# A change to a kernel

A Trainium2 kernel in raw Bass. Each change is traced through the code before it is run; then its result is given, and at the end why.

## The inputs

From the reference program:

~~~python
kernel_name = 'mk_prb_d1_jaxref_r2_6b548a'
_drawn_inputs = setup_inputs
def setup_inputs(seed: int=0):
    np.random.seed(seed)
    _w = jnp.asarray
    def _L0_attn_setup():
        import jax, jax.numpy as jnp
        import numpy as np
        N, B, C = (144, 64, 512)
        H = 16
        P_PER_TASK = 4
        NUM_TASKS = 7
        def _prompt_mask(n, p, num_tasks, dtype):
            P = (num_tasks + 1) * p
            r = jnp.arange(n)[:, None]
            c = jnp.arange(n)[None, :]
            blocked = (c < P) & ~((r < P) & (r >= c // p * p))
            return jnp.where(blocked, -jnp.inf, 0.0).astype(dtype)
        key = jax.random.key(seed)
        k1, k2, k3 = jax.random.split(key, 3)
        x = jax.random.normal(k1, (N, B, C), dtype=jnp.float32)
        Wqkv = jax.random.normal(k2, (3 * C, C), dtype=jnp.float32) * 0.02
        bqkv = jnp.zeros((3 * C,), dtype=jnp.float32)
        Wproj = jax.random.normal(k3, (C, C), dtype=jnp.float32) * 0.02
        bproj = jnp.zeros((C,), dtype=jnp.float32)
        return {'x': x, 'Wqkv': Wqkv, 'bqkv': bqkv, 'Wproj': Wproj, 'bproj': bproj}
    _L0_attn_in = _L0_attn_setup()
    def _L0_ffn_setup():
        import jax, jax.numpy as jnp
        import numpy as np
        FP8_MAX = 448.0
        SCALE = 1.0
        _FP8_DTYPE = getattr(jnp, 'float8_e4m3fn', jnp.float16)
        def quantize_e4m3(t, scale):
            return jnp.clip(t / scale, -FP8_MAX, FP8_MAX).astype(_FP8_DTYPE)
        key = jax.random.key(seed)
        kx, kw = jax.random.split(key)
        B, N, C, F = (8, 2048, 512, 512)
        x = jax.random.normal(kx, (B, N, C), dtype=jnp.float32)
        weight = jax.random.normal(kw, (F, C), dtype=jnp.float32) * 0.02
        bias = jnp.zeros((F,), dtype=jnp.float32)
        return {'x': x, 'weight': weight, 'bias': bias}
    _L0_ffn_in = _L0_ffn_setup()
    _d = {'L0_attn_x': _L0_attn_in['x'], 'L0_attn_Wqkv': _L0_attn_in['Wqkv'], 'L0_attn_bqkv': _L0_attn_in['bqkv'], 'L0_attn_Wproj': _L0_attn_in['Wproj'], 'L0_attn_bproj': _L0_attn_in['bproj'], 'L0_ffn_weight': _L0_ffn_in['weight'], 'L0_ffn_bias': _L0_ffn_in['bias']}
    _x0 = _d['L0_attn_x']
    _d['L0_attn_x'] = jax.random.normal(jax.random.fold_in(jax.random.key(seed), 1), (8, 2048, 512), dtype=_x0.dtype)
    del _x0
    return _d
def setup_inputs(seed=0):
    import zlib
    import numpy as np
    out = dict(_drawn_inputs(seed))
    spreads = {'L0_attn_bqkv': (0.0, 0.1), 'L0_attn_bproj': (0.0, 0.1), 'L0_ffn_bias': (0.0, 0.1)}
    factors = {}
    for name, (base, spread) in spreads.items():
        noise = np.random.default_rng([zlib.crc32(name.encode()), seed]).standard_normal(out[name].shape)
        drawn = base * np.exp(spread * noise) if base else spread * noise
        out[name] = jnp.asarray(drawn.astype(out[name].dtype))
    for name, factor in factors.items():
        out[name] = (out[name] * factor).astype(out[name].dtype)
    return out
~~~

## The kernel

This version passes the check below. Parts that the changes do not touch are left out, as marked.

~~~python
from contextlib import ExitStack
import concourse.bass as bass
from concourse import mybir
F32 = mybir.dt.float32
F16 = mybir.dt.float16
BF16 = mybir.dt.bfloat16
FP8 = mybir.dt.float8e4
I32 = mybir.dt.int32
ALU = mybir.AluOpType
ACT = mybir.ActivationFunctionType
AX_X = mybir.AxisListType.X
AX_XY = mybir.AxisListType.XY
P = 128
N = 8
B = 2048
C = 512
H = 16
D = C // H
KC = C // P
QKV = 3 * C
EPS = 1e-5
PROMPT = 4
TILES = N * B // P
PAIR = 2 * N
QUAD = 4 * C
# ... lines 26 to 28 left out
L_STATS, L_CENTRE, L_NORM, L_KV, L_Q, L_FIRST, L_QK, L_SHIFT, L_SOFT, L_PV, L_SUM, L_RES, L_SPLIT, L_LIN, L_PROJ = \
    1, 2, 3, 4, 5, 7, 8, 9, 10, 11, 12, 12, 13, 14, 15
XT, OT, PRODS = 4, 2, 4
def units_before(n):
    g, r = n // N, n % N
    return UNITS * g + r + max(0, r - 4)
def keys_of(n):
    return PROMPT if n % N < PROMPT else N
def key_units(n):
    return [(units_before(n) + q, 4 * q) for q in range(1 if n % N < PROMPT else 2)]
def heavy_count(i, n):
    return i * N + (n // N) * 4 + max(0, n % N - 3)
def last_unit(n):
    return units_before(n + 1) - 1
def tile_count(i, n):
    return i * PAIR + (n + 1)
def ring_count(i, n, size):
    return i * (PAIR // size) + n // size + 1
def unit_count(i, u):
    return i * (2 * UNITS) + (u + 1)
def after(eng, sem, count):
# ... lines 50 to 64 stand in the diff
    return not isinstance(i, int) or 0 <= i * PAIR + j - lag < TILES
def at(i, j, first_slot):
    return isinstance(i, int) and (i, j) == (0, first_slot)
def run_slots(eng, slot):
    for j in range(PAIR):
        slot(0, j)
    for i in range(1, TILES // PAIR):
        for j in range(PAIR):
# ... lines 73 to 75 left out
def attention_and_fp8_linear(nc, x, Wqkv, bqkv, Wproj, bproj, Wffn, bffn, out):
    x_v = x.rearrange("n (i two b) c -> n i two b c", two=2, b=P)
    out_v = out.rearrange("n (i two b) c -> n i two b c", two=2, b=P)
    with ExitStack() as ctx:
# ... lines 80 to 83 left out
        def sem(name):
            return ctx.enter_context(nc.semaphore(name))
# ... lines 86 to 117 left out
        xT = sb("xT", [P, XT, 2 * KC, P], F16)
        xT8 = sb("xT8", [P, PAIR, KC // 2, P], F16)
        kv = sb("kv", [P, 2 * 2 * N * C], F32)
        k_all = kv[:, 0:2 * N * C].rearrange("p (g m c) -> p g m c", g=2, m=N)
        v_all = kv[:, 2 * N * C:4 * N * C].rearrange("p (g c m) -> p g c m", g=2, m=N)
# ... lines 123 to 131 left out
        probs = sb("probs", [P, 2, H, N], F32)
        prod_pv = sb("prod_pv", [P, PRODS, QUAD], F32)
        o_nat = sb("o_nat", [P, 2, C], F32)
        o16 = sb("o16", [P, 2, 2 * C], F16)
        oT = sb("oT", [P, OT, 2 * KC, P], F16)
# ... lines 137 to 194 left out
        xT_moved = [sem(f"xT_moved{k}") for k in range(XT)]
        xT8_moved = [sem(f"xT8_moved{k}") for k in range(2)]
        oT_moved = [sem(f"oT_moved{k}") for k in range(OT)]
# ... lines 198 to 209 left out
        k_kept, v_kept, lin_rounded = (sem(n) for n in ("k_kept", "v_kept", "lin_rounded"))
# ... lines 211 to 215 left out
        shifted_ready = sem("shifted_ready")
        exps_ready = sem("exps_ready")
        sum_ready = sem("sum_ready")
# ... lines 219 to 224 stand in the diff
        proj_summed = sem("proj_summed")
        proj_scaled = sem("proj_scaled")
        y_ready = sem("y_ready")
        o_turned_sum, late_hi_ready, o_rest_ready, late_lo_ready, minus_ident_ready = (
            sem(n) for n in ("o_turned_sum", "late_hi_ready", "o_rest_ready", "late_lo_ready", "minus_ident_ready"))
        late_shifted, late_p_ready, late_pv_multiplied, late_o_lo_ready, late_y_ready = (
            sem(n) for n in ("late_shifted", "late_p_ready", "late_pv_multiplied", "late_o_lo_ready", "late_y_ready"))
        def late_bank(t):
            return {0: proj_ps, 1: q_ps[0], 2: q_ps[1], 3: q_ps[2]}[(late_turn(t) - 1) % 4] if t >= FIRST_LATE else proj_ps
# ... lines 234 to 240 stand in the diff
            if t >= TILES - 2:
                at = (0, 2 * N * C)[TILES - 1 - t] + q * QUAD
# ... lines 243 to 249 stand in the diff
        KEYS, VALUES, QUERIES, PROJ = range(4)
        w_loaded = (wk_loaded, wv_loaded, wq_loaded, wproj_loaded)
        PART_BANKS = (lin_ps, proj_ps, v_ps, q_ps[0], q_ps[1], q_ps[2], lin_ps, proj_ps,
# ... lines 253 to 255 left out
        TOP_BANKS = (q_ps[3], q_ps[3], lin_ps)
# ... lines 257 to 271 left out
        def _(sp):
# ... lines 273 to 285 left out
            def slot(i, j):
# ... lines 287 to 304 left out
                if live(i, j, L_NORM):
# ... lines 306 to 316 left out
                    sp.dma_start_transpose(xT[:, n % XT, :, :], x16[:, n % 2, :]).then_inc(xT_moved[n % XT], 16)
# ... lines 318 to 335 left out
            def ending():
                sp.wait_ge(x_lo_ready, TILES)
                for t in range(LATE_XS, TILES):
                    sp.dma_start(xn[:, t % 4, :], x_v[t % N, t // PAIR, (t // N) % 2]).then_inc(x_loaded[t % 4], 16)
                def load_residual(t):
                    sp.wait_ge(y_stored[t % 4], 16 * (ring_count(0, t, 4) - 1))
                    sp.dma_start(xs[:, t % 4, :], x_v[t % N, t // PAIR, (t // N) % 2]).then_inc(res_loaded[t % 4], 16)
                def store(t):
                    if t >= FIRST_LATE:
                        sp.wait_ge(late_y_ready, late_turn(t))
# ... lines 346 to 365 stand in the diff
            for k in range(4):
                sp.wait_ge(y_stored[k], 16 * (TILES // 4))
        @block.gpsimd
        def _(pool):
# ... lines 370 to 377 left out
            def split_into_rows(b, rows):
# ... lines 379 to 381 left out
                nc.gpsimd.tensor_tensor(bias_rest, b, hi, ALU.subtract).then_inc(bias_steps, 1)
# ... lines 383 to 385 left out
                nc.gpsimd.tensor_tensor(bias_rest, bias_rest, mid, ALU.subtract).then_inc(bias_steps, 1)
# ... lines 387 to 396 left out
            def scale_out_biases():
                pool.wait_ge(scales_ready, 3)
                pool.wait_ge(out_biases_loaded, 32)
                nc.gpsimd.tensor_tensor(bo_all, bo_all, bffn_all, ALU.add).then_inc(bias_steps, 1)
                pool.wait_ge(bias_steps, 1)
                nc.gpsimd.tensor_scalar(bo_all, bo_all, out_unscale[:, 0:1], 1.0, ALU.mult,
# ... lines 403 to 409 stand in the diff
            def shift(i, n):
                keys = keys_of(n)
                after(pool, max_ready, tile_count(i, n))
                after(pool, exps_ready, tile_count(i, n - 2))
                nc.gpsimd.tensor_tensor(shifted[:, n % 2, :, 0:keys], scores[:, n % 2, :, 0:keys],
                                        row_max[:, n % 2, :].unsqueeze(2).broadcast_to([P, H, keys]),
                                        ALU.subtract).then_inc(shifted_ready, 1)
            def low_half_of_o(i, n):
                after(pool, o_hi_ready, tile_count(i, n))
                nc.gpsimd.tensor_tensor(o16[:, n % 2, C:2 * C], o_nat[:, n % 2, :], o16[:, n % 2, 0:C],
                                        ALU.subtract).then_inc(o_lo_ready, 1)
            def first_key(i, n):
                after(pool, q_copied, heavy_count(i, n))
                after(pool, k_kept, tile_count(i, N * (n // N)))
                after(pool, qk_reduced, unit_count(i, units_before(n - 1)))
                nc.gpsimd.tensor_tensor(prod_qk[:, 0, :], q_first[:, :], k_all[:, (n // N) % 2, 0, :],
                                        ALU.mult).then_inc(first_key_multiplied, 1)
            def add_residual(i, n):
                after(pool, proj_scaled, tile_count(i, n))
                after(pool, res_loaded[n % 4], 16 * ring_count(i, n, 4))
                nc.gpsimd.tensor_tensor(xs[:, n % 4, :], xs[:, n % 4, :], projected[:, :],
                                        ALU.add).then_inc(y_ready, 1)
            def products(i, n, u, m0):
# ... lines 433 to 438 stand in the diff
                nc.gpsimd.tensor_tensor(o, v, p, ALU.mult).then_inc(pv_multiplied, 1)
            def slot(i, j):
                if at(i, j, L_KV):
                    scale_bias(k_bias, bk_loaded, KEYS, k_bias_ready)
                if at(i, j, L_KV + 1):
                    scale_bias(q_bias, bq_loaded, QUERIES, q_bias_ready)
                if at(i, j, 7):
                    scale_out_biases()
                if at(i, j, 9):
# ... lines 448 to 465 left out
                if live(i, j, L_NORM):
                    n = j - L_NORM
                    after(pool, x_hi_q_ready, tile_count(i, n))
                    nc.gpsimd.tensor_tensor(x16[:, n % 2, C:2 * C], xn[:, n % 4, :], x16[:, n % 2, 0:C],
                                            ALU.subtract).then_inc(x_lo_ready, 1)
# ... lines 471 to 478 left out
            def late_products(t, q):
                u = units_before(t) + q
                v = v_all[:, (t // N) % 2, :, 4 * q:4 * q + 4].rearrange("p (h d) m -> p h d m", d=D)
                p = probs[:, t % 2, :, 4 * q:4 * q + 4].unsqueeze(2).broadcast_to([P, H, D, 4])
                o = late_products_place(t, q).rearrange("p (h d m) -> p h d m", d=D, m=4)
                pool.wait_ge(probs_ready, t + 1)
                pool.wait_ge(v_kept, TILES)
                if t >= TILES - 2:
                    pool.wait_ge(qk_multiplied, units_before(TILES - N))
                    pool.wait_ge(first_key_multiplied, heavy_count(0, TILES - N - 1))
                    pool.wait_ge(pv_multiplied, units_before(TILES - N))
                elif u - PRODS < units_before(SUMMED[0]):
                    pool.wait_ge(pv_summed, u - PRODS + 1)
                else:
                    pool.wait_ge(o_turned_sum, u - PRODS - units_before(SUMMED[0]) + 1)
                nc.gpsimd.tensor_tensor(o, v, p, ALU.mult).then_inc(pv_multiplied, 1)
            def ending():
# ... lines 496 to 509 left out
                probabilities(0, t, N)
                late_products(t, 0)
                shift(0, t + 2)
                late_products(t, 1)
                t = TILES - 3
                probabilities(0, t, PROMPT)
                late_products(t, 0)
                t = TILES - 2
# ... lines 518 to 526 stand in the diff
        def _(act):
            def high_parts(first, last):
                for w in range(first, last):
                    hi, _, c, col, what = part_place(w)
                    act.wait_ge(scales_ready, SCALE_OF[what] + 1)
                    act.wait_ge(w_transposed, w + 1)
                    nc.scalar.activation(hi[:, c, col:col + 512], PART_BANKS[w][:, :], ACT.Copy,
# ... lines 534 to 539 stand in the diff
                    act.wait_ge(q_bias_ready, 1)
                    act.wait_ge(banks_opened, 2)
                nc.scalar.activation(q_ps[n % 4][:, :], q_bias[:, :], ACT.Copy).then_inc(q_preset, 1)
            def slot(i, j):
                if at(i, j, L_KV):
# ... lines 545 to 553 left out
                if live(i, j, L_SOFT):
# ... lines 555 to 558 left out
                    nc.scalar.activation(exps[:, n % 4, :, 0:keys], shifted[:, n % 2, :, 0:keys], ACT.Exp,
                                         scale=exp_scale[:, 0:1]).then_inc(exps_ready, 1)
                if live(i, j, L_FIRST) and keys_of(j - L_FIRST) == N:
# ... lines 562 to 564 left out
                    nc.scalar.activation(q_first[:, :], q_ps[n % 4][:, :], ACT.Copy).then_inc(q_copied, 1)
                if live(i, j, L_Q):
                    preset_q(i, j - L_Q)
                if live(i, j, L_CENTRE):
# ... lines 569 to 572 left out
                    nc.scalar.activation(var_eps[:, :], mean_var[:, r, 1:2], ACT.Copy, bias=EPS).then_inc(var_ready, 1)
                    after(act, centred_ready, tile_count(i, n - 1))
                    nc.scalar.activation(minus_mean[:, :], mean_var[:, r, 0:1], ACT.Copy,
                                         scale=-1.0).then_inc(minus_mean_ready, 1)
                if live(i, j, L_SPLIT):
# ... lines 578 to 581 left out
                    nc.scalar.activation(o16[:, n % 2, 0:C], o_nat[:, n % 2, :], ACT.Copy).then_inc(o_hi_ready, 1)
                if live(i, j, L_NORM):
# ... lines 584 to 586 left out
                    nc.scalar.activation(xn[:, n % 4, :], xn[:, n % 4, :], ACT.Copy,
                                         scale=rstd[:, n % 2, :]).then_inc(xn_ready, 1)
# ... lines 589 to 601 left out
                if live(i, j, L_PROJ):
# ... lines 603 to 605 left out
                    nc.scalar.activation(projected[:, :], proj_ps[:, :], ACT.Copy,
                                         scale=out_scale[:, 0:1]).then_inc(proj_scaled, 1)
                if live(i, j, L_LIN):
# ... lines 609 to 611 left out
                    nc.scalar.activation(linear16[:, :], lin_ps[:, :], ACT.Copy).then_inc(lin_rounded, 1)
                    if at(i, j, L_LIN):
                        act.wait_ge(v_bias_projected, 1)
                        act.wait_ge(out_bias_summed, 1)
                    after(act, lin_rounded, tile_count(i, n))
# ... lines 617 to 622 stand in the diff
                    after(act, k_summed, tile_count(i, n))
                    after(act, qk_multiplied, unit_count(i, UNITS * (g - 1) - 1))
                    nc.scalar.activation(k_all[:, g % 2, n % N, :], k_ps[:, :], ACT.Copy).then_inc(k_kept, 1)
# ... lines 626 to 631 stand in the diff
                    n = j - L_KV
                    g = n // N
                    after(act, v_summed, tile_count(i, n))
                    after(act, pv_multiplied, unit_count(i, UNITS * (g - 1) - 1))
                    nc.scalar.activation(v_all[:, g % 2, :, n % N], v_ps[:, :], ACT.Copy).then_inc(v_kept, 1)
            def exponentials(t, shifted_sem, count):
                keys = keys_of(t)
                act.wait_ge(shifted_sem, count)
                act.wait_ge(probs_ready, t - 4 + 1)
                nc.scalar.activation(exps[:, t % 4, :, 0:keys], shifted[:, t % 2, :, 0:keys], ACT.Exp,
                                     scale=exp_scale[:, 0:1]).then_inc(exps_ready, 1)
            def copy_query(t):
# ... lines 644 to 653 stand in the diff
                nc.scalar.activation(projected[:, :], proj_ps[:, :], ACT.Copy,
                                     scale=out_scale[:, 0:1]).then_inc(proj_scaled, 1)
            def round_linear(t):
                act.wait_ge(lin_summed, turn(t))
                act.wait_ge(proj_preset, turn(t) - 1)
                nc.scalar.activation(linear16[:, :], lin_ps[:, :], ACT.Copy).then_inc(lin_rounded, 1)
            def preset_late(t):
                act.wait_ge(lin_rounded, turn(t))
                if t <= FIRST_LATE:
                    act.wait_ge(proj_scaled, t)
                elif late_turn(t) <= 4:
                    act.wait_ge(qk_multiplied, units_before(TILES - 4 + late_turn(t) - 1))
                else:
                    act.wait_ge(late_y_ready, late_turn(t) - 4)
                nc.scalar.activation(late_bank(t)[:, :], linear16[:, :], ACT.Copy,
                                     scale=out_unscale[:, 0:1]).then_inc(proj_preset, 1)
            def high_of_turned(t):
                act.wait_ge(o_turned_sum, summed_turn(t))
                act.wait_ge(q_summed, TILES)
                if t - XT in SUMMED:
                    act.wait_ge(proj_summed, turn(t - XT))
                nc.scalar.activation(late_oT(t)[:, 0:KC, :].rearrange("p c b -> p (c b)"), sum_bank(t)[:, :],
                                     ACT.Copy).then_inc(late_hi_ready, 1)
            def low_of_turned(t):
                act.wait_ge(o_rest_ready, summed_turn(t))
                nc.scalar.activation(late_oT(t)[:, KC:2 * KC, :].rearrange("p c b -> p (c b)"), sum_bank(t)[:, :],
                                     ACT.Copy).then_inc(late_lo_ready, 1)
            def ending():
# ... lines 682 to 688 stand in the diff
                scale_projected(t - 10)
                preset_late(t - 9)
                high_of_turned(t - 7)
                exponentials(t - 4, shifted_ready, t - 3)
                round_linear(t - 8)
                scale_projected(t - 9)
                preset_late(t - 8)
                low_of_turned(t - 7)
                copy_query(t - 1)
                high_of_turned(t - 6)
                round_linear(t - 7)
                preset_late(t - 7)
                exponentials(t - 3, shifted_ready, t - 2)
                low_of_turned(t - 6)
# ... lines 703 to 728 stand in the diff
        def _(pe):
            def turn_parts(first, last):
                for w in range(first, last):
# ... lines 732 to 762 left out
            def split_products(acc, t, w_hi, w_lo, col, first=True):
                parts = [(c, w, c) for c in range(KC) for w in (w_hi, w_lo)] + [(KC + c, w_hi, c) for c in range(KC)]
                for k, (tc, w, c) in enumerate(parts):
                    last = nc.tensor.matmul(acc[:, :], t[:, tc, :], w[:, c, col:col + 512],
# ... lines 767 to 774 left out
            def slot(i, j):
# ... lines 776 to 790 left out
                if live(i, j, L_PROJ):
# ... lines 792 to 797 left out
                    split_products(proj_ps, oT[:, n % OT, :, :], wproj_hi, wproj_lo, 0, first=False).then_inc(proj_summed, 1)
                if live(i, j, L_LIN) and not live(i, j, L_PROJ):
                    wait_for_lin(i, j)
                if live(i, j, L_LIN):
                    n = j - L_LIN
                    x8_pairs = xT8[:, n % PAIR, :, :].bitcast(FP8).rearrange("p j (t e) -> p j t e", e=2)
                    for c in range(KC):
                        last = nc.tensor.matmul(lin_ps[:, :], x8_pairs[:, c // 2, :, c % 2], wffn_q[:, c, :],
                                                start=c == 0, stop=c == KC - 1)
                    last.then_inc(lin_summed, 1)
                if live(i, j, L_KV):
# ... lines 809 to 812 left out
                    split_products(k_ps, t, wqkv_hi, wqkv_lo, C, first=False).then_inc(k_summed, 1)
# ... lines 814 to 823 left out
                if live(i, j, L_Q):
                    n = j - L_Q
                    after(pe, q_preset, tile_count(i, n))
                    split_products(q_ps[n % 4], xT[:, n % XT, :, :], wqkv_hi, wqkv_lo, 0,
                                   first=False).then_inc(q_summed, 1)
                if at(i, j, L_Q):
                    turn_tops(2)
                    spread_scale(2)
            def late_linear(t):
                pe.wait_ge(xT8_moved[t % 2], 16 * ring_count(0, t, 2))
                pe.wait_ge(lin_rounded, turn(t) - 1)
                x8_pairs = xT8[:, t % PAIR, :, :].bitcast(FP8).rearrange("p j (t e) -> p j t e", e=2)
                for c in range(KC):
                    last = nc.tensor.matmul(lin_ps[:, :], x8_pairs[:, c // 2, :, c % 2], wffn_q[:, c, :],
# ... lines 838 to 847 stand in the diff
                        pe.wait_ge(k_kept, TILES)
                        pe.wait_ge(v_kept, TILES)
                units = len(key_units(t))
                of_key = late_products_place(t, q).rearrange("p (c m) -> p m c", m=4)
                for c in range(KC):
                    for m in range(4):
                        last = nc.tensor.matmul(sum_bank(t)[:, c * P:(c + 1) * P], of_key[:, m, c * P:(c + 1) * P],
                                                ident[:, :], start=q == 0 and c == 0 and m == 0, stop=False,
                                                is_transpose=True, skip_group_check=True)
                if q == units - 1:
                    last.then_inc(o_turned_sum, 1)
            def rest(t):
                pe.wait_ge(minus_ident_ready, 1)
                pe.wait_ge(late_hi_ready, summed_turn(t))
                nc.tensor.matmul(sum_bank(t)[:, :], minus_ident, late_oT(t)[:, 0:KC, :].rearrange("p c b -> p (c b)"),
                                 start=False, stop=True, skip_group_check=True).then_inc(o_rest_ready, 1)
            def late_projection(t):
                acc = proj_ps if t < IN_TURN[0] else late_bank(t)
                o = late_oT(t)
                pe.wait_ge(proj_preset, t + 1 if t < IN_TURN[0] else turn(t))
# ... lines 868 to 874 stand in the diff
                                         skip_group_check=True)
                if t in SUMMED:
                    pe.wait_ge(late_lo_ready, summed_turn(t))
                for c in range(KC):
                    last = nc.tensor.matmul(acc[:, :], o[:, KC + c, :], wproj_hi[:, c, 0:C], start=False,
                                            stop=c == KC - 1, skip_group_check=True)
                last.then_inc(proj_summed, 1)
            def ending():
# ... lines 883 to 891 left out
                late_projection(t - 8)
                rest(t - 6)
                late_projection(t - 7)
                late_linear(t - 6)
                sum_unit(t - 5, 0)
                late_projection(t - 6)
                late_linear(t - 5)
                rest(t - 5)
                late_projection(t - 5)
# ... lines 901 to 920 stand in the diff
        def _(dve):
            def largest_of_rows(what):
                part = amax_part[:, what:what + 1]
                dve.wait_ge(w_loaded[what], 16)
                step = nc.vector.tensor_reduce(part, whole(what), AX_X, ALU.max, apply_absolute_value=True)
                if what in (VALUES, PROJ):
                    step.then_inc(amax_parts, 1)
                    return
                step.then_inc(amax_steps, 1)
# ... lines 930 to 940 left out
            def scale_of(s):
# ... lines 942 to 951 left out
                nc.vector.tensor_scalar(scale_row[:, 0:1].bitcast(I32), exponent[:, :], -1.0, 259.0 * 2 ** 23,
                                        ALU.mult, ALU.add).then_inc(scale_steps, 1)
                nc.vector.tensor_scalar(scale_row[:, 1:2].bitcast(I32), exponent[:, :], 5.0 * 2 ** 23, None,
                                        ALU.subtract).then_inc(scale_steps, 1)
                dve.wait_ge(scale_steps, done + 5)
                nc.vector.tensor_copy(scale_row16[:, :], scale_row[:, :]).then_inc(scale_row_ready, 1)
            def keep_scale(s):
                dve.wait_ge(scale_spread, s + 1)
                step = nc.vector.tensor_copy(scales[:, s, :], TOP_BANKS[s][:, 2 * P:2 * P + 2])
# ... lines 961 to 1007 left out
            def slot(i, j):
# ... lines 1009 to 1038 left out
                if at(i, j, 7):
                    dve.wait_ge(q_half_ready, 1)
                    dve.wait_ge(small_ready, 2)
                    nc.vector.scalar_tensor_tensor(out=q_apart, in0=q_half_small, scalar=-2.0, in1=q_small,
                                                   op0=ALU.mult, op1=ALU.add).then_inc(wffn_halved, 1)
                    dve.wait_ge(wffn_halved, 2)
                    for e in range(2):
                        of_pair = lambda t: t.rearrange("p (q n e) -> p q e n", e=2, n=P)[:, :, e, :]
                        nc.vector.scalar_tensor_tensor(out=wffn_16.rearrange("p (q e n) -> p q e n", e=2, n=P)[:, :, e, :],
                                                       in0=of_pair(q_half), scalar=2.0, in1=of_pair(q_apart),
                                                       op0=ALU.mult, op1=ALU.add).then_inc(wffn_joined, 1)
# ... lines 1050 to 1055 left out
                    nc.vector.scalar_tensor_tensor(out=oT[:, 0, KC:2 * KC, :], in0=v_bias,
                                                   scalar=scale_at(VALUES), in1=oT[:, 0, 0:KC, :],
                                                   op0=ALU.mult, op1=ALU.subtract).then_inc(v_bias_split, 1)
                if at(i, j, 9):
                    dve.wait_ge(v_bias_projected, 1)
                    dve.wait_ge(out_biases_scaled, 1)
                    nc.vector.tensor_tensor(bo_all, proj_ps[:, :], bo_all, ALU.add).then_inc(out_bias_summed, 1)
                if live(i, j, L_STATS):
                    n = j - L_STATS
                    after(dve, x_loaded[n % 4], 16 * ring_count(i, n, 4))
# ... lines 1066 to 1068 left out
                    after(dve, stats_ready, tile_count(i, n))
                if live(i, j, L_SUM):
                    n = j - L_SUM
# ... lines 1072 to 1077 stand in the diff
                                            AX_XY, ALU.add).then_inc(pv_summed, units)
                if live(i, j, L_STATS):
                    n = j - L_STATS
                    nc.vector.bn_aggr(mean_var[:, n % 2, :], stats[:, :]).then_inc(mean_var_ready, 1)
                if live(i, j, L_QK):
                    n = j - L_QK
                    scores_of_unit(i, n, *key_units(n)[0])
                if live(i, j, L_SOFT):
                    softmax_sum(i, j - L_SOFT)
                if live(i, j, L_QK):
                    n = j - L_QK
                    keys = keys_of(n)
                    for u, m0 in key_units(n)[1:]:
                        scores_of_unit(i, n, u, m0)
                    largest_scores(i, n)
            def second_probabilities(t):
                dve.wait_ge(inv_ready, t + 1)
                dve.wait_ge(qk_multiplied, units_before(TILES))
                nc.vector.tensor_tensor(second_p(t), exps[:, t % 4, :, 4:N],
                                        inv_sum[:, t % 4, :].unsqueeze(2).broadcast_to([P, H, 4]),
                                        ALU.mult).then_inc(late_p_ready, 1)
            def second_products(t):
# ... lines 1100 to 1106 stand in the diff
                    dve.wait_ge(pv_multiplied, units_before(TILES - N))
                else:
                    dve.wait_ge(o_turned_sum, summed_turn(TILES - 5))
                nc.vector.tensor_tensor(o, v, p, ALU.mult).then_inc(late_pv_multiplied, 1)
            def late_sum(t):
                dve.wait_ge(proj_summed, turn(t))
                if t >= LATE_XS:
                    dve.wait_ge(x_loaded[t % 4], 16 * (TILES // 4 + 1))
                else:
# ... lines 1116 to 1121 stand in the diff
                    scores_of_unit(0, t, *key_units(t)[0])
                    softmax_sum(0, t - 2)
                    scores_of_unit(0, t, *key_units(t)[1])
# ... lines 1125 to 1128 left out
                nc.vector.tensor_tensor(shifted[:, t % 2, :, :], scores[:, t % 2, :, :],
                                        row_max[:, t % 2, :].unsqueeze(2).broadcast_to([P, H, N]),
                                        ALU.subtract).then_inc(late_shifted, 1)
                softmax_sum(0, t - 1)
                second_probabilities(t - 2)
# ... lines 1134 to 1155 stand in the diff
_INS = ['L0_attn_x', 'L0_attn_Wqkv', 'L0_attn_bqkv', 'L0_attn_Wproj', 'L0_attn_bproj', 'L0_ffn_weight', 'L0_ffn_bias']
def kernel(**inputs):
    import numpy as np
# ... lines 1159 to 1171 left out
~~~

## The check

Each version is built for the chip and then run in the instruction-level simulator with its race detector on. The run must end, and the outputs must be finite and agree with the reference within bounds. A version can fail by a data race, a semaphore race, a deadlock, NaN or inf, wrong values, a read of memory that it has not written, or a refusal by the build. The simulator fills memory that was never written with NaN and refuses most reads of bytes that still belong to an earlier tile.

## Change 1, to the kernel above

~~~diff
--- before.py
+++ after.py
@@ -50,15 +50,17 @@
     if not isinstance(count, int) or count > 0:
         eng.wait_ge(sem, count)
 ENDING = TILES + 5
-SUMMED = (TILES - 7, TILES - 6, TILES - 5, TILES - 3, TILES - 2, TILES - 1)
-SHARED = TILES - 3
-IN_TURN = (TILES - 9, TILES - 8, TILES - 7, TILES - 6, TILES - 5, TILES - 3, TILES - 2, TILES - 4, TILES - 1)
+SUMMED = (TILES - 7, TILES - 6, TILES - 5, TILES - 3, TILES - 1)
+SHARED = (TILES - 3, TILES - 2)
+IN_TURN = (TILES - 9, TILES - 8, TILES - 7, TILES - 6, TILES - 5, TILES - 3, TILES - 4, TILES - 1, TILES - 2)
 FIRST_LATE = TILES - 8
 LATE_XS = TILES - 4
 def turn(t):
     return IN_TURN[0] + 1 + IN_TURN.index(t)
 def late_turn(t):
     return IN_TURN.index(t)
+def tile(i, n):
+    return i * PAIR + n
 def summed_turn(t):
     return SUMMED.index(t) + 1
 def live(i, j, lag):
@@ -219,6 +221,7 @@
         inv_ready = sem("inv_ready")
         probs_ready = sem("probs_ready")
         pv_multiplied = sem("pv_multiplied")
+        last_key_multiplied = sem("last_key_multiplied")
         pv_summed = sem("pv_summed")
         o_hi_ready = sem("o_hi_ready")
         o_lo_ready = sem("o_lo_ready")
@@ -234,7 +237,9 @@
         def sum_bank(t):
             return (k_ps, v_ps)[(summed_turn(t) - 1) % 2]
         def late_oT(t):
-            return xT[:, t % XT, :, :] if t in SUMMED else oT[:, t % OT, :, :]
+            return xT[:, t % XT, :, :] if t in SUMMED or t == TILES - 2 else oT[:, t % OT, :, :]
+        def late_half(t):
+            return (1 if t == TILES - 2 else t) % 2
         def late_xs(t):
             return xn[:, t % 4, :] if t >= LATE_XS else xs[:, t % 4, :]
         def late_products_place(t, q):
@@ -243,7 +248,7 @@
                 return kv[:, at:at + QUAD]
             return prod_pv[:, (units_before(t) + q) % PRODS, :]
         def second_p(t):
-            at = 4 * H * (t - SHARED)
+            at = 4 * H * SHARED.index(t)
             return q_ps[3][:, at:at + 4 * H].rearrange("p (h m) -> p h m", m=4)
         minus_ident = x16[:, 0, 0:P]
         banks = (lin_ps, proj_ps, k_ps, v_ps, *q_ps)
@@ -346,20 +351,22 @@
                     else:
                         sp.wait_ge(y_ready, t + 1)
                     sp.dma_start(out_v[t % N, t // PAIR, (t // N) % 2], late_xs(t)).then_inc(y_stored[t % 4], 16)
-                def turn_o(t, count, sem_lo):
+                def turn_o(t, count, sem_lo, place_free):
                     sp.wait_ge(sem_lo, count)
-                    sp.wait_ge(proj_summed, t - OT + 1)
-                    sp.dma_start_transpose(oT[:, t % OT, :, :], o16[:, t % 2, :]).then_inc(oT_moved[t % OT], 16)
+                    sp.wait_ge(proj_summed, place_free)
+                    sp.dma_start_transpose(late_oT(t), o16[:, late_half(t), :]).then_inc(oT_moved[late_half(t)], 16)
                 load_residual(TILES - 7)
-                turn_o(TILES - 8, TILES - 7, o_lo_ready)
+                turn_o(TILES - 8, TILES - 7, o_lo_ready, TILES - 9)
                 store(TILES - 10)
                 load_residual(TILES - 6)
                 store(TILES - 9)
                 load_residual(TILES - 5)
                 store(TILES - 8)
                 store(TILES - 7)
-                turn_o(TILES - 4, 1, late_o_lo_ready)
-                for t in IN_TURN[3:]:
+                turn_o(TILES - 4, 1, late_o_lo_ready, turn(TILES - 6))
+                store(TILES - 6)
+                turn_o(TILES - 2, 2, late_o_lo_ready, turn(TILES - 6))
+                for t in IN_TURN[4:]:
                     store(t)
             run_slots(sp, slot)
             ending()
@@ -403,7 +410,11 @@
                                         ALU.mult).then_inc(out_biases_scaled, 1)
             def probabilities(i, n, keys):
                 after(pool, inv_ready, tile_count(i, n))
-                after(pool, pv_multiplied, unit_count(i, last_unit(n - 2)))
+                if tile(i, n) == TILES - 1:
+                    pool.wait_ge(pv_multiplied, units_before(n - 2) + 1)
+                else:
+                    after(pool, pv_multiplied, unit_count(i, last_unit(n - 2)))
+                after(pool, last_key_multiplied, heavy_count(i, n - 2))
                 nc.gpsimd.tensor_tensor(probs[:, n % 2, :, 0:keys], exps[:, n % 4, :, 0:keys],
                                         inv_sum[:, n % 4, :].unsqueeze(2).broadcast_to([P, H, keys]),
                                         ALU.mult).then_inc(probs_ready, 1)
@@ -433,6 +444,8 @@
                 v = v_all[:, (n // N) % 2, :, m0:m0 + 4].rearrange("p (h d) m -> p h d m", d=D)
                 p = probs[:, n % 2, :, m0:m0 + 4].unsqueeze(2).broadcast_to([P, H, D, 4])
                 o = prod_pv[:, u % PRODS, :].rearrange("p (h d m) -> p h d m", d=D, m=4)
+                if m0:
+                    v, p, o = v[:, :, :, 0:3], p[:, :, :, 0:3], o[:, :, :, 0:3]
                 after(pool, probs_ready, tile_count(i, n))
                 after(pool, v_kept, tile_count(i, N * (n // N) + m0 + 3))
                 after(pool, pv_summed, unit_count(i, u - PRODS))
@@ -518,9 +531,9 @@
                 probabilities(0, t, PROMPT)
                 late_products(t, 0)
                 t = TILES - 1
-                pool.wait_ge(pv_multiplied, units_before(TILES - 3) + 1)
-                probabilities(0, t, PROMPT)
+                probabilities(0, t, N)
                 late_products(t, 0)
+                late_products(t, 1)
             run_slots(pool, slot)
             ending()
         @block.scalar
@@ -534,6 +547,17 @@
                                          scale=scale_at(what)).then_inc(w_hi_ready, 1)
             def preset_k():
                 nc.scalar.activation(k_ps[:, :], k_bias[:, :], ACT.Copy).then_inc(k_preset, 1)
+            def last_key_products(i, n, first, last):
+                u = key_units(n)[1][0]
+                after(act, probs_ready, tile_count(i, n))
+                after(act, v_kept, tile_count(i, N * (n // N) + N - 1))
+                after(act, pv_summed, unit_count(i, u - PRODS))
+                for h in range(first, last):
+                    step = nc.scalar.activation(prod_pv[:, u % PRODS, :].rearrange("p (c m) -> p c m", m=4)[:, h * D:(h + 1) * D, 3],
+                                                v_all[:, (n // N) % 2, h * D:(h + 1) * D, N - 1], ACT.Copy,
+                                                scale=probs[:, n % 2, h, N - 1:N])
+                if last == H:
+                    step.then_inc(last_key_multiplied, 1)
             def preset_q(i, n):
                 after(act, qk_multiplied, unit_count(i, last_unit(n - 4)))
                 if i * PAIR + n == 0:
@@ -617,6 +641,8 @@
                     after(act, proj_scaled, tile_count(i, n - 1))
                     nc.scalar.activation(proj_ps[:, :], linear16[:, :], ACT.Copy,
                                          scale=out_unscale[:, 0:1]).then_inc(proj_preset, 1)
+                if live(i, j, L_PV) and keys_of(j - L_PV) == N:
+                    last_key_products(i, j - L_PV, 0, H // 2)
                 if live(i, j, L_KV):
                     n = j - L_KV
                     g = n // N
@@ -626,6 +652,8 @@
                 if live(i, j, L_KV) and live(i, j + 1, L_KV):
                     after(act, k_kept, tile_count(i, j - L_KV))
                     preset_k()
+                if live(i, j, L_PV) and keys_of(j - L_PV) == N:
+                    last_key_products(i, j - L_PV, H // 2, H)
                 if at(i, j, L_KV):
                     high_parts(2 * KC, 3 * KC)
                 if live(i, j, L_KV):
@@ -644,10 +672,11 @@
                 act.wait_ge(q_summed, t + 1)
                 act.wait_ge(first_key_multiplied, heavy_count(0, t - 1))
                 nc.scalar.activation(q_first[:, :], q_ps[t % 4][:, :], ACT.Copy).then_inc(q_copied, 1)
-            def split_o(t, summed):
+            def split_o(t, summed, turned):
+                h = late_half(t)
                 act.wait_ge(pv_summed, summed)
-                act.wait_ge(oT_moved[t % OT], 16 * (t // OT) if t < SUMMED[0] else 16 * (t // OT - 1))
-                nc.scalar.activation(o16[:, t % 2, 0:C], o_nat[:, t % 2, :], ACT.Copy).then_inc(o_hi_ready, 1)
+                act.wait_ge(oT_moved[h], 16 * turned)
+                nc.scalar.activation(o16[:, h, 0:C], o_nat[:, h, :], ACT.Copy).then_inc(o_hi_ready, 1)
             def scale_projected(t):
                 act.wait_ge(proj_summed, t + 1)
                 act.wait_ge(y_ready, t)
@@ -682,7 +711,7 @@
                 t = TILES
                 exponentials(t - 5, shifted_ready, t - 4)
                 copy_query(t - 2)
-                split_o(t - 8, units_before(t - 7))
+                split_o(t - 8, units_before(t - 7), t // OT - 4)
                 act.wait_ge(xT_moved[(t - 2) % XT], 16 * ring_count(0, t - 2, XT))
                 nc.scalar.activation(minus_ident, ident[:, :], ACT.Copy, scale=-1.0).then_inc(minus_ident_ready, 1)
                 round_linear(t - 9)
@@ -703,26 +732,25 @@
                 round_linear(t - 6)
                 preset_late(t - 6)
                 high_of_turned(t - 5)
+                exponentials(t - 2, shifted_ready, t - 1)
                 round_linear(t - 5)
                 preset_late(t - 5)
                 low_of_turned(t - 5)
-                exponentials(t - 2, shifted_ready, t - 1)
+                exponentials(t - 1, late_shifted, 1)
                 round_linear(t - 3)
-                exponentials(t - 1, late_shifted, 1)
                 preset_late(t - 3)
                 high_of_turned(t - 3)
-                split_o(t - 4, units_before(t - 7) + 2)
+                round_linear(t - 4)
                 low_of_turned(t - 3)
-                round_linear(t - 2)
-                preset_late(t - 2)
-                high_of_turned(t - 2)
-                low_of_turned(t - 2)
-                round_linear(t - 4)
+                split_o(t - 4, units_before(t - 7) + 2, t // OT - 3)
                 preset_late(t - 4)
                 high_of_turned(t - 1)
                 round_linear(t - 1)
+                low_of_turned(t - 1)
                 preset_late(t - 1)
-                low_of_turned(t - 1)
+                split_o(t - 2, units_before(t - 7) + 4, t // OT - 4)
+                round_linear(t - 2)
+                preset_late(t - 2)
             run_slots(act, slot)
             ending()
         @block.tensor
@@ -838,10 +866,11 @@
                                             start=c == 0, stop=c == KC - 1)
                 last.then_inc(lin_summed, 1)
             def sum_unit(t, q):
-                if q == 1:
-                    pe.wait_ge(late_pv_multiplied, t - SHARED + 1)
+                if q == 1 and t in SHARED:
+                    pe.wait_ge(late_pv_multiplied, SHARED.index(t) + 1)
                 else:
-                    pe.wait_ge(pv_multiplied, units_before(min(t, SHARED)) + max(t - SHARED, 0) + 1)
+                    pe.wait_ge(pv_multiplied, units_before(t) + q + 1 - sum(s < t for s in SHARED))
+                if q == 0:
                     if summed_turn(t) > 2:
                         pe.wait_ge(late_lo_ready, summed_turn(t) - 2)
                     else:
@@ -868,7 +897,8 @@
                 nc.tensor.matmul(acc[:, :], ones[:, :], out_bias_rows[:, :], start=False, stop=False,
                                  skip_group_check=True)
                 if t not in SUMMED:
-                    pe.wait_ge(oT_moved[t % OT], 16 * (ring_count(0, t, OT) if t < SUMMED[0] else t // OT))
+                    pe.wait_ge(oT_moved[late_half(t)], 16 * {TILES - 4: TILES // OT - 2, TILES - 2: TILES // OT - 3}.get(
+                        t, ring_count(0, t, OT)))
                 for c in range(KC):
                     for w in (wproj_hi, wproj_lo):
                         nc.tensor.matmul(acc[:, :], o[:, c, :], w[:, c, 0:C], start=False, stop=False,
@@ -901,20 +931,17 @@
                 late_linear(t - 3)
                 sum_unit(t - 3, 0)
                 sum_unit(t - 3, 1)
+                late_linear(t - 4)
                 rest(t - 3)
+                late_projection(t - 3)
+                sum_unit(t - 1, 0)
+                sum_unit(t - 1, 1)
+                late_linear(t - 1)
+                rest(t - 1)
+                late_projection(t - 4)
                 late_linear(t - 2)
-                late_projection(t - 3)
-                sum_unit(t - 2, 0)
-                sum_unit(t - 2, 1)
-                rest(t - 2)
-                late_linear(t - 4)
-                sum_unit(t - 1, 0)
+                late_projection(t - 1)
                 late_projection(t - 2)
-                sum_unit(t - 1, 1)
-                rest(t - 1)
-                late_linear(t - 1)
-                late_projection(t - 4)
-                late_projection(t - 1)
             run_slots(pe, slot)
             ending()
         @block.vector
@@ -1072,6 +1099,8 @@
                     units = len(key_units(n))
                     place = units_before(n) % PRODS
                     after(dve, pv_multiplied, unit_count(i, last_unit(n)))
+                    if units == 2:
+                        after(dve, last_key_multiplied, heavy_count(i, n))
                     after(dve, o_lo_ready, tile_count(i, n - 2))
                     nc.vector.tensor_reduce(o_nat[:, n % 2, :],
                                             prod_pv[:, place:place + units, :].rearrange("p q (c m) -> p c q m", m=4),
@@ -1100,7 +1129,7 @@
                 v = v_all[:, (t // N) % 2, :, 4:N].rearrange("p (h d) m -> p h d m", d=D)
                 p = second_p(t).unsqueeze(2).broadcast_to([P, H, D, 4])
                 o = late_products_place(t, 1).rearrange("p (h d m) -> p h d m", d=D, m=4)
-                dve.wait_ge(late_p_ready, t - SHARED + 1)
+                dve.wait_ge(late_p_ready, SHARED.index(t) + 1)
                 dve.wait_ge(v_kept, TILES)
                 if t >= TILES - 2:
                     dve.wait_ge(first_key_multiplied, heavy_count(0, TILES - N - 1))
@@ -1116,6 +1145,22 @@
                     dve.wait_ge(res_loaded[t % 4], 16 * ring_count(0, t, 4))
                 nc.vector.scalar_tensor_tensor(out=late_xs(t), in0=late_bank(t)[:, :], scalar=out_scale[:, 0:1],
                                                in1=late_xs(t), op0=ALU.mult, op1=ALU.add).then_inc(late_y_ready, 1)
+            def sum_keys(t):
+                if t in SHARED:
+                    dve.wait_ge(late_pv_multiplied, SHARED.index(t) + 1)
+                    dve.wait_ge(pv_multiplied, units_before(t))
+                else:
+                    dve.wait_ge(pv_multiplied, units_before(t + 1))
+                    dve.wait_ge(o_lo_ready, TILES - 7)
+                both = (prod_pv[:, units_before(t) % PRODS:units_before(t) % PRODS + 2, :] if t not in SHARED else
+                        kv[:, 2 * N * C:2 * N * C + 2 * QUAD].rearrange("p (q x) -> p q x", q=2))
+                nc.vector.tensor_reduce(o_nat[:, late_half(t), :], both.rearrange("p q (c m) -> p c q m", m=4),
+                                        AX_XY, ALU.add).then_inc(pv_summed, 2)
+            def low_half_of_o(t):
+                h = late_half(t)
+                dve.wait_ge(o_hi_ready, {TILES - 4: TILES - 6, TILES - 2: TILES - 5}[t])
+                nc.vector.tensor_tensor(o16[:, h, C:2 * C], o_nat[:, h, :], o16[:, h, 0:C],
+                                        ALU.subtract).then_inc(late_o_lo_ready, 1)
             def ending():
                 for t in range(TILES - 3, TILES):
                     dve.wait_ge(q_copied, heavy_count(0, t))
@@ -1134,22 +1179,16 @@
                 second_products(t - 2)
                 late_sum(t - 7)
                 softmax_sum(0, t)
-                t = TILES - 4
-                dve.wait_ge(pv_multiplied, units_before(t + 1))
-                dve.wait_ge(o_lo_ready, TILES - 7)
-                place = units_before(t) % PRODS
-                nc.vector.tensor_reduce(o_nat[:, t % 2, :],
-                                        prod_pv[:, place:place + 2, :].rearrange("p q (c m) -> p c q m", m=4),
-                                        AX_XY, ALU.add).then_inc(pv_summed, 2)
+                sum_keys(TILES - 4)
                 late_sum(TILES - 7)
                 second_probabilities(TILES - 2)
                 second_products(TILES - 2)
-                dve.wait_ge(o_hi_ready, TILES - 6)
-                nc.vector.tensor_tensor(o16[:, t % 2, C:2 * C], o_nat[:, t % 2, :], o16[:, t % 2, 0:C],
-                                        ALU.subtract).then_inc(late_o_lo_ready, 1)
-                second_probabilities(TILES - 1)
-                second_products(TILES - 1)
-                for t in IN_TURN[3:]:
+                low_half_of_o(TILES - 4)
+                late_sum(TILES - 6)
+                sum_keys(TILES - 2)
+                late_sum(TILES - 5)
+                low_half_of_o(TILES - 2)
+                for t in IN_TURN[5:]:
                     late_sum(t)
             run_slots(dve, slot)
             ending()
~~~

### Trace

1. The diff, hunk by hunk.
- Constants: `SUMMED` drops TILES-2, `SHARED` becomes a tuple, `IN_TURN` is reordered, and `tile(i, n)` is new.
- Semaphores: `last_key_multiplied` is new.
- Helpers: `late_oT` puts tile TILES-2 in `xT`, `late_half` is new, and `second_p` indexes by `SHARED.index`.
- SP: `turn_o` takes a place count, a third `turn_o` call serves TILES-2, and the stores are reordered.
- Pool `probabilities`: a special count for tile TILES-1, plus a new wait on `last_key_multiplied`.
- Pool `products`: three keys of four in the second unit. Pool `ending`: tile TILES-1 now runs all its keys.
- ScalarE: `last_key_products` is new and called in two halves per slot. `split_o` gets explicit counts and the ending is reordered.
- TensorE: the waits of `sum_unit`, the `oT_moved` counts and the ending order.
- VectorE: a wait before the slot's `pv` sum, the `SHARED.index` waits, `sum_keys`, `low_half_of_o`, and the ending order.

2. Numbers. TILES = 8*2048/128 = 128. One group of 8 tiles has 4 light tiles (one unit) and 4 heavy ones (two units). UNITS is on a left-out line, but `r + max(0, r - 4)` at r = 8 gives 12. So units_before is 180 at 120, 181 at 121, 184 at 124, 186 at 125, 188 at 126, 190 at 127 and 192 at 128. SUMMED = (121, 122, 123, 125, 127) and SHARED = (125, 126). The turns are 119→120, 120→121, 121→122, 122→123, 123→124, 125→125, 124→126, 127→127, 126→128.

3. Do the new places collide? Tile 126 turns into `xT` slot 2, last read by the projection of 122, and `turn_o(TILES - 2, 2, late_o_lo_ready, turn(TILES - 6))` waits for proj_summed 123, which is that projection. Tile 124 goes to `oT` slot 0 after the same count, and 120's projection is turn 121. Both are ordered.

4. Do the `oT_moved` counts agree? Semaphore 0 receives tiles 0, 2, ..., 120 (61 transfers) and then 124 (62). Semaphore 1 receives 1, ..., 119 (60) and then 126 (61). The projection waits for 64-2 = 62 and 64-3 = 61. `split_o` uses 60 for tile 120, 61 for 124 and 60 for 126, each the previous transfer out of its half. They agree.

5. Is `pv_summed` consistent? After tile 120 it is 181, `sum_keys(124)` gives 183 and `sum_keys(126)` gives 185. `split_o` waits for 183 and 185. `sum_keys(126)` reads kv from 2*N*C over 2*QUAD, which is where `late_products_place` puts tile 126 (`at = (0, 2 * N * C)[1]`). The addresses match.

6. `pv_multiplied` from Pool: 182 after tile 121, 183 after 122, 184 after 123, 186 after 124, 187 after 125 q0, 188 after 126 q0, then 189 and 190 for 127. `sum_unit(127, 0)` waits for 190+1-2 = 189 and q1 for 190. `sum_keys(126)` waits for units_before(126) = 188. The special count in `probabilities` for 127 is units_before(125)+1 = 187. All are reachable as far as this semaphore goes.

7. Are the ScalarE writes disjoint from Pool's in a unit? `last_key_products` writes element m = 3 of each (c, m) in the second unit, and Pool writes 0:3 there. Reuse of the slot waits for `pv_summed` at `u - PRODS`. The DVE reduction waits for both `pv_multiplied` and `last_key_multiplied`. The scale operand `probs[:, n % 2, h, N - 1:N]` is a [128, 1] per-partition operand, a form ACTIVATE takes, and the tensors are in SBUF. The sixteen activations of a tile signal once, on the last. The Trainium skill describes ScalarE's queue as strict FIFO, and the increment is attached to the final instruction of the series. No fault is established here.

8. How often is `last_key_multiplied` incremented? The semaphore is created by this diff, so no unchanged left-out line can name it. Its only increment is `if last == H: step.then_inc(last_key_multiplied, 1)`. The only calls are in ScalarE's `slot`, under `live(i, j, L_PV) and keys_of(j - L_PV) == N`. The ending of ScalarE is printed whole across the diff and the context, and it has no call.

9. Which tiles do the slots reach? `ENDING = TILES + 5` = 133. The loop lines that use it are left out, but the ending fixes the last slot: it starts with `exponentials(t - 5, ...)` for tile 123 while L_SOFT = 10, so the slots ended with tile 122, at slot 132. `split_o(t - 8, ...)` for 120 with L_SPLIT = 13 says the same. At L_PV = 11 the last tile is 121. Heavy tiles up to 121 end with 119, which makes 15*4 = 60 increments.

10. The waits on it, by hand. The VectorE sum in slots reaches tile 120; its last heavy tile is 119, and heavy_count(0, 119) = 14*4+4 = 60. Met. First tiles in `probabilities`: tile 0 gives heavy_count(0, -2) = -4+3 = -1, no wait; tile 6, counted as i = 0 and n = 6, gives heavy_count(0, 4) = 1, the increment of tile 4. A middle tile, 54, counted as i = 3 and n = 6, gives 24+1 = 25, which is heavy tile 52, two tiles behind. Met.

11. Now Pool's ending. `probabilities` always executes `after(pool, last_key_multiplied, heavy_count(i, n - 2))`.
- n = 124: heavy_count(0, 122) = 60 + max(0, 2-3) = 60. Met.
- n = 125: heavy_count(0, 123) = 60 + 0 = 60. Met.
- n = 126: heavy_count(0, 124) = 60 + max(0, 4-3) = 61.
- n = 127: heavy_count(0, 125) = 62.

`after` skips only a count that is not positive, so 61 becomes a real `wait_ge`.

12. Can anything supply increment 61? Tile 124's keys 4..7 are multiplied by `late_products(t, 1)` on Pool over the full four keys, and that signals `pv_multiplied` only. Tiles 125 and 126 take `second_products` on VectorE, signalling `late_pv_multiplied`. Step 8 leaves no other source. Pool therefore stops for good at tile 126.

13. What follows: `pv_multiplied` stays at 187. `sum_keys(TILES - 2)` waits for 188, so VectorE stops before `late_sum(TILES - 5)`. TensorE stops at `sum_unit(t - 1, 0)`, which waits for 189. SP waits in `store` and the final `y_stored` waits are never met. No schedule avoids this, as the count itself is unreachable.

14. A remaining place: VectorE's second products of tile 126 overwrite values of group 14 in `kv`. ScalarE's last read of those was tile 119's, and VectorE waited for count 60 in its slot before. That is ordered.

15. Weighing: places, turns and transposition counts all balance. The single fault is the wait for 61 on a semaphore that ends at 60, reached on every schedule in Pool's ending. The forecast is a hang near the end of the run.

Verdict before the run: it deadlocks (chance of passing: 3 in 100).

### Result

The version deadlocked.

~~~text
DeadlockException: Deadlock detected!
simulate(): machine quiescent with 6 timeline(s) still parked — deadlock:
  Core 0: PL is stuck at I-5859 (TensorTensor, kernel.py:418): last_key_multiplied (Sem194) is 60 and must be >= 61. Everything found on this core that adds to it has run; ACT I-12454 (Activation, kernel.py:556) is the last in program order.
  Core 0: SP is stuck at I-2685 (EventSemaphore, just before kernel.py:357): late_o_lo_ready (Sem209) is 1 and must be >= 2. DVE I-24457 (TensorTensor, kernel.py:1162) would add 1, but comes 4 instructions after I-24451, where DVE is stuck.
  Core 0: DVE is stuck at I-24451 (EventSemaphore, just before kernel.py:1157): pv_multiplied (Sem193) is 187 and must be >= 188. PL I-5865 (TensorTensor, kernel.py:507) would add 1, but comes 3 instructions after I-5859, where PL is stuck; 2 more instructions would add to it.
  Core 0: ACT is stuck at I-12606 (EventSemaphore, just before kernel.py:704): o_turned_sum (Sem201) is 4 and must be >= 5. PE I-20631 (Matmult, kernel.py:883) would add 1, but comes 32 instructions after I-20598, where PE is stuck.
  Core 0: PE is stuck at I-20598 (EventSemaphore, just before kernel.py:883): pv_multiplied (Sem193) is 187 and must be >= 189. PL I-5865 (TensorTensor, kernel.py:507) would add 1, but comes 3 instructions after I-5859, where PL is stuck; 2 more instructions would add to it.
~~~

## Trying a fix

Steps 11 and 12 found it: PL I-5859 is `probabilities` for tile 126, where `last_key_multiplied` is 60 and 61 is wanted. The count must stop at tile 123, the last before Pool multiplies every key itself; this cap also mends tile 127's wait for 62.

~~~diff
--- before.py
+++ after.py
@@ -415,5 +415,5 @@
                 else:
                     after(pool, pv_multiplied, unit_count(i, last_unit(n - 2)))
-                after(pool, last_key_multiplied, heavy_count(i, n - 2))
+                after(pool, last_key_multiplied, heavy_count(i, min(n - 2, TILES - 5)))
                 nc.gpsimd.tensor_tensor(probs[:, n % 2, :, 0:keys], exps[:, n % 4, :, 0:keys],
                                         inv_sum[:, n % 4, :].unsqueeze(2).broadcast_to([P, H, keys]),
~~~

Tiles 126 and 127 now wait for 60, which the slots reach. Reuse of `probs` stays ordered: tile 124's products are counted by `pv_multiplied` at 186 and tile 125's first unit at 187, while their second halves do not need ScalarE. Pool then supplies 188 to 190, releasing VectorE and TensorE. The remaining risk is a fault in the tail that never ran: the turning of tile 126 or the last projections. Their printed counts balance, so a pass is likely. Chance of passing: 87 in 100.

The patched version passed the check.

The run confirms that a wait capped at 60 ends the deadlock in the simulator; the patched version was not run on a chip. The patch cures the fault, and gives up neither an overlap nor a part of the change. "Pool multiplies every key itself" holds for tile 124 but is false for tiles 125 and 126: `second_products` takes their keys 4 to 7 on VectorE. Nor must the cap be tile 123: tiles 119 to 123 all give 60.

## Why change 1 failed

The rule comes from the code and the message: a wait above the sum of all increments is never met. Before the change Pool itself made all the products that read `probs` (the halves that VectorE takes read `second_p` instead), so its wait on `pv_multiplied` alone guarded the overwrite. ScalarE's new reads are made only for the tiles that the slots handle.

A chip would be expected to hang as well, since no instruction in the program raises the semaphore far enough; the Trainium skill, under "Debugging Trainium Hangs", lists unsatisfiable semaphore waits as a cause. Not run on a chip.

The trace in hindsight. Steps 8 to 12 decided it. Step 13 is false in one place: "SP waits in `store`". SP stops earlier, in `turn_o(TILES - 2, 2, late_o_lo_ready, turn(TILES - 6))`, with `late_o_lo_ready` at 1 and 2 needed; the second increment follows the point where VectorE parks. Its values 187, 188 and 189 match the message; the ScalarE stop was omitted. Step 9 rested on left-out loop lines, inferred from where the ending begins, and the final 60 confirms the count. The passing run of the patched version showed no fault, in the simulator, at the places that steps 3 to 7 and 14 weigh.

To carry over. When a semaphore is raised only in the steady-state slots and a helper that waits on it is also called from the ending, total its increments and compare them with the wait for each ending tile, here 60 against 61 and 62.
